# Gated causal linear attention block with layer norm and ternary weights

A Trainium2 kernel in raw Bass for eight cores, and a series of changes to it. Each change is traced through the code, then its result is given.

The kernel handles 4096 rows in four passes of 1024, each with 160 matmul groups: V projection, Q and K projection, then gate and output projection. Attention units run in slots beside the Q, K and first gate groups, using PSUM banks px, pa, po and pz, while the projections rotate through the three pj banks. Layer norm tiles for the next pass are normalised into xn and transposed into one of three big buffers, by tensor and scalar for the first two blocks of x and by DMA from sync for the rest. The buffers xln and xn share SBUF bytes with attention buffers. Explicit semaphores order all engines, and gpsimd streams weight chunks and stores y.

## The inputs

The reference program's inputs, by name, type and shape, before any split over the cores:

~~~text
L0_attn_x: float32 [8, 4096, 2048]
L0_attn_Wq: float32 [2048, 2048]
L0_attn_bq: float32 [2048]
L0_attn_Wk: float32 [2048, 2048]
L0_attn_bk: float32 [2048]
L0_attn_Wv: float32 [2048, 2048]
L0_attn_bv: float32 [2048]
L0_attn_Wo: float32 [2048, 2048]
L0_attn_bo: float32 [2048]
L0_ffn_W: float32 [2048, 2048]
L0_ffn_ln_w: float32 [2048]
L0_ffn_ln_b: float32 [2048]
~~~

## The kernel

This version passes the check below. Parts that the changes do not touch are left out, as marked.

~~~python
import numpy as np
import ml_dtypes
from contextlib import ExitStack
import concourse.bass as bass
import concourse.mybir as mybir
from concourse.bass_utils import run_bass_kernel_spmd
F32 = mybir.dt.float32
BF16 = mybir.dt.bfloat16
AF = mybir.ActivationFunctionType
ALU = mybir.AluOpType
AX = mybir.AxisListType.X
S = 4096
D = 2048
H = 16
T = 1024
NP = S // T
NT = D // 128
MT = T // 128
EPS_LN = 1e-5
EPS_AT = 1e-6
N_CORES = 8
NG = 160
QK0 = 32
FO0 = 96
NCHUNK = 20
LAST_SLOT = 69
NB = 3
VP = 258
VM = H // 2 * VP
HC = 129
SCALE_SLOT = 18
def tern_slot(hb):
    return 21 + 2 * hb
TERN_AT = {tern_slot(hb): hb for hb in range(32)}
C_AT = {tern_slot(8 * n + 7) + 2: n for n in range(4)}
B_AT = {tern_slot(8 * n + 7) + 3: n for n in range(4)}
def abs_step(a):
    return 16 + 2 * a if a < 8 else QK0 + 2 * (a - 8) + 1
ABS_AT = {abs_step(a): a for a in range(16)}
def ln_step(p, m):
    if p == 0:
        return 122 + 4 * m
    return 5 + 6 * m if m < 4 else 108 + 12 * (m - 4)
LN_AT = [{ln_step(p, m): (p + 1) * MT + m for m in range(MT)} if p + 1 < NP else {}
         for p in range(NP)]
def x_step(p, m):
    return ln_step(p, m) - (5 if p == 0 or m < 4 else 6 if m == 4 else 10)
X_AT = [{x_step(p, m): (p + 1) * MT + m for m in range(MT)} if p + 1 < NP else {}
        for p in range(NP)]
def of_fo(i):
    n, m = divmod(i - FO0, 16)
    return n, m % 8, m >= 8
def turn_of_banks():
    turn = []
    for g in range(NP * NG):
        turn.append(("g", g))
        t = g - QK0
        if t == SCALE_SLOT:
            turn.append(("scale", 0))
# ... lines 60 to 64 left out
TURN = turn_of_banks()
PLACE = {what: k for k, what in enumerate(TURN)}
def v_ones_col(h):
    return h // 2 * VP + h % 2 * 129
def unit(p, h, s):
    return (p * H + h) * 2 + s
def slot_units(t):
    hh, r = divmod(t - 1, 4)
    def head(h, s):
        return (h, s) if 0 <= h < H else None
    if r == 0:
        return head(hh - 2, 1), head(hh - 1, 0), None
    if r == 1:
        return None, None, head(hh - 1, 0)
    if r == 2:
        return head(hh - 1, 0), head(hh - 1, 1), None
    return None, None, head(hh - 1, 1)
def build_nc():
    nc = bass.Bass("TRN2", target_bir_lowering=False, dynamic_dma_scratch_size=8192)
    x_in = nc.dram_tensor("x", [S, D], F32, kind="ExternalInput")
    y_out = nc.dram_tensor("y", [S, D], F32, kind="ExternalOutput")
    wv_in = nc.dram_tensor("w_v", [4, 128, 8192], F32, kind="ExternalInput")
    wqk_in = nc.dram_tensor("w_qk", [8, 128, 8192], F32, kind="ExternalInput")
    wo_in = nc.dram_tensor("w_o", [4, 128, 8192], F32, kind="ExternalInput")
    wf_in = nc.dram_tensor("w_f", [4, 128, 8192], F32, kind="ExternalInput")
    bq_in = nc.dram_tensor("b_q", [128, NT], F32, kind="ExternalInput")
    bk_in = nc.dram_tensor("b_k", [128, NT], F32, kind="ExternalInput")
    bv_in = nc.dram_tensor("b_v", [128, D], F32, kind="ExternalInput")
    bo_in = nc.dram_tensor("b_o", [128, D], F32, kind="ExternalInput")
    lnw_in = nc.dram_tensor("lnw", [128, NT], F32, kind="ExternalInput")
    lnb_in = nc.dram_tensor("lnb", [128, NT], F32, kind="ExternalInput")
    identb_in = nc.dram_tensor("identb", [128, 128], BF16, kind="ExternalInput")
    maskb_in = nc.dram_tensor("maskb", [128, 128], BF16, kind="ExternalInput")
    wscf = nc.dram_tensor("wscf", [4, 128, 8192], BF16, kind="Internal")
    with ExitStack() as ctx:
        e_ = ctx.enter_context
        def sb(name, shape, dt, cx=None):
            return (cx or ctx).enter_context(nc.sbuf_tensor(name, shape, dt))
# ... lines 103 to 131 left out
        with ExitStack() as cx:
            tf = [sb(f"tf{i}", [128, 512], F32, cx) for i in range(2)]
            to = [sb(f"to{i}", [128, 512], F32, cx) for i in range(2)]
            with ExitStack() as cy:
                qh = [sb(f"qh{i}", [128, T], BF16, cy) for i in range(2)]
                kh = [sb(f"kh{i}", [128, T], BF16, cy) for i in range(2)]
                ktok = [sb(f"ktok{i}", [128, 512], BF16, cy) for i in range(4)]
                am = [sb(f"am{i}", [128, 512], BF16, cy) for i in range(2)]
                otok = [sb(f"otok{i}", [128, 512], BF16, cy) for i in range(4)]
                ch = sb("ch", [128, 3 * HC], F32, cy)
                kvb = [sb(f"kvb{i}", [128, 4 * HC], BF16, cy) for i in range(2)]
                c3 = sb("c3", [128, 512], F32, cy)
            with ExitStack() as cy:
                xln = [sb(f"xln{i}", [128, D], F32, cy) for i in range(2)]
                xn = [sb(f"xn{i}", [128, D], BF16, cy) for i in range(2)]
                big = [sb(f"big{i}", [128, MT * VM], BF16, cy) for i in range(2)]
                with ExitStack() as cz:
# ... lines 149 to 154 left out
        pj = [e_(nc.psum_tensor(f"pj{i}", [128, 512], F32)) for i in range(NB)]
        px = [e_(nc.psum_tensor(f"px{i}", [128, 512], F32)) for i in range(2)]
        pa = e_(nc.psum_tensor("pa", [128, 512], F32))
        po = e_(nc.psum_tensor("po", [128, 512], F32))
        pz = e_(nc.psum_tensor("pz", [128, 512], F32))
        pxt = [t.ap().bitcast(BF16) for t in px]
        ptr = pxt + [t.ap().bitcast(BF16) for t in (pa, po)]
        def sem(name):
            return e_(nc.semaphore(name))
        s_id = sem("id")
        s_ini = sem("ini")
        s_w = [[sem(f"w{i}_{j}") for j in range(4)] for i in range(3)]
        s_x = [sem(f"x{i}") for i in range(4)]
        s_xt = [sem(f"xt{i}") for i in range(2)]
        s_xr = [sem(f"xr{i}") for i in range(4)]
        s_ys = [sem(f"ys{i}") for i in range(4)]
        s_br = [sem(f"br{i}") for i in range(2)]
        s_kt = [sem(f"kt{i}") for i in range(4)]
        s_ot = [sem(f"ot{i}") for i in range(4)]
        s_stg = [sem(f"stg{i}") for i in range(2)]
        s_wst = [sem(f"wst{i}") for i in range(2)]
        s_mm = sem("mm")
        s_scl = sem("scl")
        s_tr = sem("tr")
        s_cmm = sem("cmm")
        s_bmm = sem("bmm")
        s_a = sem("a")
        s_kv = sem("kv")
        s_out = sem("out")
        s_aseq = sem("aseq")
        s_evq = sem("evq")
        s_silu = sem("silu")
        s_abs = sem("abs")
        s_wp = sem("wp")
        s_xc = sem("xc")
        s_c3 = sem("c3")
        s_cb = sem("cb")
# ... lines 192 to 197 left out
        s_lnb = sem("lnb")
        s_kq = sem("kq")
        s_vev = sem("vev")
        s_fev = sem("fev")
        s_oev = sem("oev")
        s_yd = sem("yd")
        s_am = sem("am")
        s_ch = sem("ch")
        s_st = sem("st")
        s_nrm = sem("nrm")
        s_bn = sem("bn")
        s_xn = sem("xn")
        s_ter = sem("ter")
        s_wsum = sem("wsum")
        s_thr = sem("thr")
        INI_ALL = 5 * 16
        def xbuf(p):
            return big[(2 * p) % 3]
        def vbuf(p):
            return big[(2 * p + 1) % 3]
        def outs(p, h, s):
            return bass.AP(vbuf(p), s * 4 * VM + h * 128,
                           [[MT * VM, 128], [VM, 4], [1, 128]])
        def kv_out(u, j):
            if j < 3:
                return px[u % 2][:, j * HC:(j + 1) * HC]
            return pz[:, u % 2 * HC:(u % 2 + 1) * HC]
        def o_out(j):
            if j < 3:
                return po[:, j * HC:(j + 1) * HC]
            return pz[:, 2 * HC:3 * HC]
        def blocks(ap):
            return ap.rearrange("p (j c) -> p j c", c=128)
        block = e_(nc.Block())
        @block.sync
        def _(sync):
            def load_first(m):
                if m >= 4:
                    sync.wait_ge(s_xn, m - 3)
                sync.dma_start(out=xfirst[m % 4][:, :],
                               in_=x_in[m * 128:(m + 1) * 128, :]
                               ).then_inc(s_x[m % 4], 16)
            def load_x(g):
                p, m = divmod(g, MT)
                if m == (0 if p == 1 else 4):
                    sync.wait_ge(s_nrm, p * 32)
                    for b in range(4):
                        sync.wait_ge(s_ot[b], 16 * 8 * p)
                sync.wait_ge(s_xn, g - 1)
                sync.dma_start(out=xln[g % 2][:, :],
                               in_=x_in[g * 128:(g + 1) * 128, :]
                               ).then_inc(s_x[g % 2], 16)
            def transpose_x(g):
                p, m = divmod(g, MT)
                if m == 0:
                    sync.wait_ge(s_mm, (p - 1) * NG)
                sync.wait_ge(s_xn, g + 1)
                sync.dma_start_transpose(
                    out=xbuf(p)[:, 0:NT * T].rearrange(
                        "p (i t) -> p i t", t=T)[:, :, m * 128:(m + 1) * 128],
                    in_=xn[g % 2][:, :]).then_inc(s_xt[g % 2], 16)
            def load_bias(p, e):
                k = p * 8 + e
                if 2 <= e < 6:
                    sync.wait_ge(s_vev, p * 32 + (e - 1) * 8)
                elif e >= 6:
                    sync.wait_ge(s_oev, p * 32 + (e - 5) * 8)
                elif p > 0:
                    sync.wait_ge(s_oev, (p - 1) * 32 + (e + 3) * 8)
                src = (bv_in, bo_in)[e // 4]
                n = e % 4
                sync.dma_start(
                    out=brow[k % 2][:, :],
                    in_=src[:, n * 512:(n + 1) * 512]
                    ).then_inc(s_br[k % 2], 16)
            def transpose_k(u, p, h, s):
                sync.wait_ge(s_kq, p * 64 + h * 4 + 2 + s + 1)
                if u >= 4:
                    sync.wait_ge(s_kv, u - 3)
                sync.dma_start_transpose(out=blocks(ktok[u % 4][:, :]),
                                         in_=kh[h % 2][:, s * 512:(s + 1) * 512]
                                         ).then_inc(s_kt[u % 4], 16)
            def transpose_out(u, p, h, s):
                sync.wait_ge(s_nrm, u + 1)
                sync.dma_start_transpose(out=outs(p, h, s), in_=otok[u % 4][:, :]
                                         ).then_inc(s_ot[u % 4], 16)
            def load_piece(k):
                n, q = divmod(k % 16, 4)
                if k < 2:
                    sync.wait_ge(s_xn, MT)
                elif k < 18:
                    sync.wait_ge(s_abs, k - 1)
                else:
                    sync.wait_ge(s_wst[k % 2], 16 * ((k - 16) // 2))
                sync.dma_start(out=stg[k % 2][:, :],
                               in_=wf_in[n, :, q * D:(q + 1) * D]
                               ).then_inc(s_stg[k % 2], 16)
            def store_piece(b):
                n, q = divmod(b, 4)
                sync.wait_ge(s_wp, 2 * b + 2)
                sync.dma_start(out=wscf[n, :, q * D:(q + 1) * D],
                               in_=wpr[b % 2][:, 0:D]
                               ).then_inc(s_wst[b % 2], 16)
            def ternary(i):
                t = i - QK0
                if i == 13:
                    sync.wait_ge(s_mm, 12)
                    load_piece(0)
                    load_piece(1)
                if i - 1 in ABS_AT:
                    load_piece(ABS_AT[i - 1] + 2)
                if t - 1 in TERN_AT and TERN_AT[t - 1] % 2 == 1:
                    store_piece(TERN_AT[t - 1] // 2)
                if t - 2 in TERN_AT and TERN_AT[t - 2] % 2 == 1:
                    b = TERN_AT[t - 2] // 2
                    if b < 14:
                        load_piece(b + 18)
            load_first(0)
            load_first(1)
            load_bias(0, 0)
            sync.wait_ge(s_w[0][1], 16)
            load_first(2)
            sync.wait_ge(s_w[0][2], 16)
            load_first(3)
            load_bias(0, 1)
            for m in range(4, MT):
                load_first(m)
            for p in range(NP):
                for i in range(NG):
                    if QK0 <= i <= QK0 + LAST_SLOT:
                        t = i - QK0
                        z = slot_units(t)[0]
                        if z:
                            transpose_out(unit(p, *z), p, *z)
                        if i < FO0 and t % 4 >= 2:
                            transpose_k(unit(p, t // 4, t % 2), p, t // 4, t % 2)
                    if p == 0:
                        ternary(i)
                    if i in (8, 16, 24, 32):
                        load_bias(p, i // 8 + 1)
                    if i in X_AT[p]:
                        load_x(X_AT[p][i])
                    if i - 2 in LN_AT[p] and p > 0:
                        transpose_x(LN_AT[p][i - 2])
                    if i < FO0:
                        continue
                    n, m, o = of_fo(i)
                    if o and m == 7:
                        if n < 2:
                            load_bias(p, 6 + n)
                        elif p + 1 < NP:
                            load_bias(p + 1, n - 2)
        @block.gpsimd
        def _(gpsimd):
            def load_chunk(c):
                p, ci = divmod(c, NCHUNK)
                sl = c % 3
                if c >= 3:
                    gpsimd.wait_ge(s_mm, 8 * (c - 2))
                if ci < 4:
                    src = wv_in[ci, :, :]
                elif ci < 12:
                    src = wqk_in[ci - 4, :, :]
                elif ci % 2 == 0:
                    n = (ci - 12) // 2
                    src = wscf[n, :, :]
                    if p == 0:
                        gpsimd.wait_ge(s_wst[0], 16 * (2 * n + 2))
                        gpsimd.wait_ge(s_wst[1], 16 * (2 * n + 2))
                else:
                    src = wo_in[(ci - 12) // 2, :, :]
                for j in range(4):
                    gpsimd.dma_start(out=ring[sl][:, j * D:(j + 1) * D],
                                     in_=src[:, j * D:(j + 1) * D]
                                     ).then_inc(s_w[sl][j], 16)
            def store_y(k):
                pn, m = divmod(k, 8)
                p, n = divmod(pn, 4)
                g = p * MT + m
                gpsimd.wait_ge(s_yd, k + 1)
                gpsimd.dma_start(
                    out=y_out[g * 128:(g + 1) * 128, n * 512:(n + 1) * 512],
                    in_=xy[k % 4][:, :]).then_inc(s_ys[k % 4], 16)
            load_chunk(0)
            gpsimd.wait_ge(s_xn, 5)
            load_chunk(1)
            gpsimd.wait_ge(s_mm, 6)
            load_chunk(2)
            for p in range(NP):
                for i in range(NG):
                    c = p * NCHUNK + (i + 1) // 8 + 2
                    if i % 8 == 7 and c < NP * NCHUNK:
                        load_chunk(c)
                    k = p * NG + i - 1
                    if k > FO0 and (k % NG == NG - 1 or i - 1 >= FO0):
                        n, m, o = of_fo(k % NG)
                        if o:
                            store_y((k // NG * 4 + n) * 8 + m)
            store_y(NP * 32 - 1)
            for i in range(4):
                gpsimd.wait_ge(s_ys[i], 16 * (NP * 32 // 4))
        @block.scalar
        def _(scalar):
            chain = 0
            def chained(i):
                nonlocal chain
                chain += 1
                i.then_inc(s_aseq, 1)
                scalar.wait_ge(s_aseq, chain)
            def ln_rs(g):
                i = g % 2
                p, m = divmod(g, MT)
                r2c = (p % 2) * MT + m
                scalar.wait_ge(s_bn, g + 1)
                chained(scalar.activation(lst[i][:, 0:1], mv[i][:, 1:2], AF.Ln,
                                          bias=eps_ln[:, :]))
                scalar.activation(lst[i][:, 1:2], lst[i][:, 0:1], AF.Exp, scale=-0.5
                                  ).then_inc(s_r, 1)
                chained(scalar.activation(lst[i][:, 2:3], lst[i][:, 0:1], AF.Exp,
                                          scale=-1.0))
                chained(scalar.activation(lst[i][:, 3:4], mv[i][:, 1:2], AF.Ln,
                                          bias=eps_ln[:, :], scale=lst[i][:, 2:3]))
                scalar.activation(r2[:, r2c:r2c + 1], lst[i][:, 3:4], AF.Exp,
                                  scale=-0.5).then_inc(s_r2, 1)
            def evict_qk(p, t):
                h, r = divmod(t, 4)
                j = p * 64 + t
                b = (bq, bk)[r // 2]
                scalar.wait_ge(s_mm, p * NG + QK0 + t + 1)
                bank = pj[PLACE["g", p * NG + QK0 + t] % NB]
                if j >= 2:
                    scalar.wait_ge(s_kq, j - 1)
                if p > 0 and t < 2:
                    scalar.wait_ge(s_yd, p * 32)
# ... lines 432 to 435 left out
            def state_first(u, h):
                if u % 2 == 1:
                    scalar.wait_ge(s_st, u)
                elif u >= 32:
                    scalar.wait_ge(s_st, u - 30)
                if u >= 2:
                    scalar.wait_ge(s_out, u - 1)
                scalar.copy(kvb[u % 2][:, 0:HC], state[:, h * HC:(h + 1) * HC]
                            ).then_inc(s_s0, 1)
            def state_rest(u):
                scalar.wait_ge(s_ch, u + 1)
                scalar.copy(kvb[u % 2][:, HC:4 * HC], ch[:, :]).then_inc(s_s13, 1)
            def attention(p, t):
                _, a, kv = slot_units(t)
                if a:
                    state_first(unit(p, *a), a[0])
                if kv:
                    state_rest(unit(p, *kv))
            def silu(p, n, m):
                j = (p * 4 + n) * 8 + m
                scalar.wait_ge(s_fev, j + 1)
                if j >= 8:
                    scalar.wait_ge(s_yd, j - 7)
                scalar.activation(sg[m][:, :], tf[j % 2][:, :], AF.Silu
                                  ).then_inc(s_silu, 1)
            def abs_piece(a):
                scalar.wait_ge(s_stg[a % 2], 16 * (a // 2 + 1))
                scalar.activation(stg[a % 2][:, :], stg[a % 2][:, :], AF.Abs,
                                  accum_out=wstat[:, a:a + 1]).then_inc(s_abs, 1)
            def weigh_piece(hb):
                b = hb // 2
                scalar.wait_ge(s_ter, hb + 1)
                for i in range(2):
                    c0 = (hb % 2) * 1024 + i * 512
                    k = (2 * hb + i) % 16
                    last = scalar.activation(
                        wpr[b % 2][:, c0:c0 + 512],
                        tern[b % 4][:, c0:c0 + 512], AF.Copy, scale=lnw[:, k:k + 1])
                last.then_inc(s_wp, 1)
            def ternary(i):
                t = i - QK0
                if i in ABS_AT:
                    abs_piece(ABS_AT[i])
                if t - 1 in TERN_AT:
                    weigh_piece(TERN_AT[t - 1])
                if t in C_AT:
                    n = C_AT[t]
                    scalar.wait_ge(s_cmm, n + 1)
                    if n > 0:
                        scalar.wait_ge(s_bmm, n)
                    scalar.copy(c3[0:3, :], pj[PLACE["c", n] % NB][0:3, :]
                                ).then_inc(s_c3, 1)
                if t in B_AT:
                    n = B_AT[t]
                    scalar.wait_ge(s_bmm, n + 1)
                    scalar.copy(c_b[:, n * 512:(n + 1) * 512],
                                pj[PLACE["b", n] % NB][:, :]).then_inc(s_cb, 1)
            def load_xr(p, n, m):
                k = (p * 4 + n) * 8 + m
                if k >= 4:
                    scalar.wait_ge(s_ys[k % 4], 16 * (k // 4))
                g = p * MT + m
                scalar.dma_start(out=xy[k % 4][:, :],
                               in_=x_in[g * 128:(g + 1) * 128, n * 512:(n + 1) * 512]
                               ).then_inc(s_xr[k % 4], 16)
            def copy_x(m):
                p = m // MT
                for half in range(2):
                    scalar.wait_ge(s_tr, 2 * m + half + 1)
                    last = scalar.copy(
                        xbuf(p)[:, 0:NT * T].rearrange("p (i t) -> p i t", t=T)[
                            :, half * 8:half * 8 + 8,
                            m % MT * 128:(m % MT + 1) * 128],
                        blocks(ptr[(2 * m + half) % 4][:, :]))
                last.then_inc(s_xc, 1)
            scalar.dma_start(out=identb[:, :], in_=identb_in[:, :]).then_inc(s_id, 16)
            scalar.dma_start(out=maskb[:, :], in_=maskb_in[:, :]).then_inc(s_ini, 16)
            scalar.dma_start(out=bq[:, :], in_=bq_in[:, :]).then_inc(s_ini, 16)
            scalar.dma_start(out=bk[:, :], in_=bk_in[:, :]).then_inc(s_ini, 16)
            scalar.dma_start(out=lnw[:, :], in_=lnw_in[:, :]).then_inc(s_ini, 16)
# ... lines 516 to 526 left out
            for p in range(NP):
                for i in range(NG):
# ... lines 529 to 533 left out
                    if i >= FO0:
                        n, m, o = of_fo(i)
                        if not o:
                            silu(p, n, m)
                    if p == 0:
                        ternary(i)
                    if i in LN_AT[p]:
                        ln_rs(LN_AT[p][i])
                    if i - 3 in LN_AT[p] and p == 0:
                        copy_x(LN_AT[p][i - 3])
                    if i >= FO0:
                        if not o and m < 4:
                            load_xr(p, n, m)
                        if o and 2 <= m < 6:
                            load_xr(p, n, m + 2)
        @block.vector
        def _(vector):
            chain = 0
            def chained(i):
                nonlocal chain
                chain += 1
                i.then_inc(s_vseq, 1)
                vector.wait_ge(s_vseq, chain)
# ... lines 557 to 571 left out
            def ln_apply(g):
                i = g % 2
                xs = xfirst[g % 4] if g < MT else xln[i]
                vector.wait_ge(s_r, g + 1)
                if g == MT:
                    vector.wait_ge(s_cb, 4)
                if 2 <= g < 2 * MT + 2:
                    vector.wait_ge(s_tr, 2 * (g - 1))
                elif g >= 2 * MT + 2:
                    vector.wait_ge(s_xt[i], 16 * ((g - 2 * MT) // 2))
                vector.tensor_scalar(xn[i][:, :], xs[:, :], mv[i][:, 0:1],
                                     lst[i][:, 1:2], ALU.subtract, ALU.mult
                                     ).then_inc(s_xn, 1)
            def evict_v(p, n, m):
                k = p * 8 + n
                vector.wait_ge(s_mm, p * NG + n * 8 + m + 1)
                if m == 0:
                    vector.wait_ge(s_br[k % 2], 16 * (k // 2 + 1))
                dst = bass.AP(vbuf(p), m * VM + n * 2 * VP,
                              [[MT * VM, 128], [VP, 2], [130, 2], [1, 128]])
                def heads(ap):
                    return ap.rearrange("p (a b c) -> p a b c", b=2, c=128)
                vector.tensor_tensor(dst, heads(pj[PLACE["g", p * NG + n * 8 + m] % NB][:, :]),
                                     heads(brow[k % 2][:, :]), ALU.add).then_inc(s_vev, 1)
            def ones_v(p):
                vector.wait_ge(s_mm, p * NG + 1)
                vector.memset(bass.AP(vbuf(p), 128,
                                      [[MT * VM, 128], [VM, MT], [VP, H // 2], [1, 2]]), 1.0)
            def finish_qk(p, t):
                h, r = divmod(t, 4)
                s = r % 2
                u = unit(p, h, s)
                j = p * 64 + t
                dst = (qh, kh)[r // 2][h % 2]
                vector.wait_ge(s_evq, j + 1)
                if u >= 4:
                    vector.wait_ge(s_out if r < 2 else s_kv, u - 3)
                vector.scalar_tensor_tensor(
                    dst[:, s * 512:(s + 1) * 512], ee[j % 2][:, :], 1.0,
                    er[j % 2][:, :], ALU.min, ALU.add).then_inc(s_kq, 1)
            def mask(u):
                vector.wait_ge(s_a, u + 1)
                if u >= 2:
                    vector.wait_ge(s_out, u - 1)
                vector.tensor_tensor(
                    blocks(am[u % 2][:, :]), blocks(pa[:, :]),
                    maskb[:, :].unsqueeze(1).broadcast_to([128, 4, 128]),
                    ALU.mult).then_inc(s_am, 1)
            def states(u, h):
                st = state[:, h * HC:(h + 1) * HC]
                vector.wait_ge(s_kv, u + 1)
                if u > 0:
                    vector.wait_ge(s_s13, u)
                    vector.wait_ge(s_st, u)
                chained(vector.tensor_tensor(ch[:, 0:HC], st, kv_out(u, 0), ALU.add))
                chained(vector.tensor_tensor(ch[:, HC:2 * HC], ch[:, 0:HC],
                                             kv_out(u, 1), ALU.add))
                vector.tensor_tensor(ch[:, 2 * HC:3 * HC], ch[:, HC:2 * HC],
                                     kv_out(u, 2), ALU.add).then_inc(s_ch, 1)
                vector.wait_ge(s_ch, u + 1)
                vector.wait_ge(s_s0, u + 1)
                vector.tensor_tensor(st, ch[:, 2 * HC:3 * HC], kv_out(u, 3), ALU.add
                                     ).then_inc(s_st, 1)
            def normalise(u, h):
                zc, vc = (128, 0) if h % 2 == 0 else (0, 1)
                first = po[:, 0:3 * HC].rearrange("p (j c) -> p j c", c=HC)
                z, r = zi[0], zi[1]
                vector.wait_ge(s_out, u + 1)
                vector.tensor_scalar(z[:, 0:3], first[:, :, zc], EPS_AT, None, ALU.add)
                chained(vector.tensor_scalar(z[:, 3:4], o_out(3)[:, zc:zc + 1], EPS_AT,
                                             None, ALU.add))
                chained(vector.reciprocal(r[:, :], z[:, :]))
                if u >= 4:
                    vector.wait_ge(s_ot[u % 4], 16 * (u // 4))
                vector.tensor_tensor(
                    blocks(otok[u % 4][:, 0:384]), first[:, :, vc:vc + 128],
                    r[:, 0:3].unsqueeze(2).broadcast_to([128, 3, 128]), ALU.mult)
                vector.tensor_scalar(otok[u % 4][:, 384:512], o_out(3)[:, vc:vc + 128],
                                     r[:, 3:4], None, ALU.mult).then_inc(s_nrm, 1)
            def attention(p, t):
                z, a, kv = slot_units(t)
                if z:
                    normalise(unit(p, *z), z[0])
                if a:
                    mask(unit(p, *a))
                if kv:
                    states(unit(p, *kv), kv[0])
            def split_lnb():
                part = lnb3[:, :].rearrange("p (i c) -> p i c", c=3)
                rest = [lnr[:, 0:NT], lnr[:, NT:2 * NT]]
                chained(vector.tensor_copy(part[:, :, 0], lnb[:, :]))
                chained(vector.tensor_tensor(rest[0], lnb[:, :], part[:, :, 0],
                                             ALU.subtract))
                chained(vector.tensor_copy(part[:, :, 1], rest[0]))
                chained(vector.tensor_tensor(rest[1], rest[0], part[:, :, 1],
                                             ALU.subtract))
                vector.tensor_copy(part[:, :, 2], rest[1]).then_inc(s_lnb, 1)
            def threshold():
                vector.wait_ge(s_abs, 16)
                vector.reduce_sum(wsum[:, :], wstat[:, :], axis=AX).then_inc(s_wsum, 1)
            def threshold_out():
                tot = pj[PLACE["scale", 0] % NB]
                vector.wait_ge(s_scl, 1)
                vector.tensor_scalar(thr[:, 0:1], tot[:, 0:1], 0.5 / (D * D), None,
                                     ALU.mult)
                vector.tensor_scalar(thr[:, 1:2], tot[:, 0:1], -0.5 / (D * D), None,
                                     ALU.mult).then_inc(s_thr, 1)
            def ternary(hb):
                b = hb // 2
                k = 16 + b
                c0 = (hb % 2) * 1024
                t = tern[b % 4][:, c0:c0 + 1024]
                w = stg[k % 2][:, c0:c0 + 1024]
                vector.wait_ge(s_stg[k % 2], 16 * (k // 2 + 1))
                vector.wait_ge(s_thr, 1)
                if b >= 4:
                    vector.wait_ge(s_cmm, b // 4)
                    vector.wait_ge(s_wp, hb - 7)
                chained(vector.tensor_scalar(t, w, thr[:, 1:2], None, ALU.is_lt))
                vector.scalar_tensor_tensor(t, w, thr[:, 0:1], t, ALU.is_gt,
                                            ALU.subtract).then_inc(s_ter, 1)
            def evict_f(p, n, m):
                j = (p * 4 + n) * 8 + m
                i = FO0 + n * 16 + m
                vector.wait_ge(s_mm, p * NG + i + 1)
                if j >= 2:
                    vector.wait_ge(s_silu, j - 1)
# ... lines 699 to 707 left out
            def evict_o(p, n, m):
                j = (p * 4 + n) * 8 + m
                i = FO0 + n * 16 + 8 + m
                k = p * 8 + 4 + n
                vector.wait_ge(s_mm, p * NG + i + 1)
                if m == 0:
                    vector.wait_ge(s_br[k % 2], 16 * (k // 2 + 1))
# ... lines 715 to 721 left out
                chained(vector.tensor_tensor(to[j % 2][:, :], to[j % 2][:, :],
                                             sg[m][:, :], ALU.mult))
                vector.wait_ge(s_xr[j % 4], 16 * (j // 4 + 1))
                vector.tensor_tensor(xy[j % 4][:, :], to[j % 2][:, :], xy[j % 4][:, :],
                                     ALU.add).then_inc(s_yd, 1)
# ... lines 727 to 737 left out
            for p in range(NP):
                for i in range(NG):
# ... lines 740 to 742 left out
                    if p == 0 and i + 3 < MT:
                        ln_apply(i + 3)
                    if p == 0 and i == QK0:
                        vector.wait_ge(s_ini, INI_ALL)
                        split_lnb()
                    if i == 0:
                        ones_v(p)
                    if i < QK0:
                        evict_v(p, i // 8, i % 8)
                    if t == 0 and 0 < p < NP - 1:
                        for b in range(2):
                            vector.wait_ge(s_xt[b], 16 * ((p - 1) * 4 + 2))
                    if 0 <= t <= LAST_SLOT:
                        attention(p, t)
                    if QK0 <= i < FO0:
                        finish_qk(p, t)
                    if i >= FO0:
                        n, m, o = of_fo(i)
                        if o:
# ... lines 762 to 776 left out
        def _(tensor):
            def take_bank(what):
                k = PLACE[what]
                if k >= NB:
# ... lines 781 to 787 left out
                    else:
# ... lines 789 to 791 left out
                        elif i < FO0:
                            tensor.wait_ge(s_evq, p * 64 + i - QK0 + 1)
                        elif (i - FO0) % 16 < 8:
                            tensor.wait_ge(
# ... lines 796 to 800 left out
            def wait_chunk(c, j):
                tensor.wait_ge(s_w[c % 3][j], 16 * (c // 3 + 1))
            def rows(p, i, c, src, m):
                bank = take_bank(("g", p * NG + i))
                for k in range(NT):
# ... lines 806 to 809 left out
                    last = tensor.matmul(
                        bank[:, :], src(k, m), ring[c % 3][:, k * 512:(k + 1) * 512],
                        start=(k == 0), stop=(k == NT - 1))
                last.then_inc(s_mm, 1)
            def columns(p, h, r, c):
                bank = take_bank(("g", p * NG + QK0 + h * 4 + r))
# ... lines 816 to 818 left out
                for k in range(NT):
                    if h % 2 == 0 and r % 2 == 0 and k % 8 == 0:
                        wait_chunk(c, r + k // 8)
                    last = tensor.matmul(
                        bank[:, :],
                        ring[c % 3][:, base + k * 256:base + k * 256 + 128],
                        x[:, k * T + tok:k * T + tok + 512],
                        start=(k == 0), stop=(k == NT - 1))
                last.then_inc(s_mm, 1)
            def scores(u, p, h, s):
                q, k = qh[h % 2], kh[h % 2]
                tensor.wait_ge(s_kq, p * 64 + h * 4 + 2 + s + 1)
                if u > 0:
                    tensor.wait_ge(s_am, u)
                for j in range(4):
                    c0 = s * 512 + j * 128
                    last = tensor.matmul(pa[:, j * 128:(j + 1) * 128],
                                         k[:, c0:c0 + 128], q[:, c0:c0 + 128],
                                         start=True, stop=True)
                last.then_inc(s_a, 1)
            def outer(u, p, h, s):
                tensor.wait_ge(s_kt[u % 4], 16 * (u // 4 + 1))
                if u >= 2:
                    tensor.wait_ge(s_st, u - 1)
                if u > 0:
                    tensor.wait_ge(s_nrm, u)
                for j in range(4):
                    v0 = (s * 4 + j) * VM + v_ones_col(h)
                    last = tensor.matmul(kv_out(u, j),
                                         ktok[u % 4][:, j * 128:(j + 1) * 128],
                                         vbuf(p)[:, v0:v0 + HC],
                                         start=True, stop=True)
                last.then_inc(s_kv, 1)
            def outputs(u, p, h, s):
                q = qh[h % 2]
                tensor.wait_ge(s_am, u + 1)
                tensor.wait_ge(s_s0, u + 1)
                tensor.wait_ge(s_s13, u + 1)
                tensor.wait_ge(s_st, u + 1)
                for j in range(4):
                    c0 = s * 512 + j * 128
# ... lines 860 to 863 left out
                    last = tensor.matmul(o_out(j), am[u % 2][:, j * 128:(j + 1) * 128],
                                         vbuf(p)[:, v0:v0 + HC],
                                         start=False, stop=True)
                last.then_inc(s_out, 1)
            def attention(p, t):
                z, a, kv = slot_units(t)
                if z:
                    outputs(unit(p, *z), p, *z)
                if a:
                    scores(unit(p, *a), p, *a)
                if kv:
                    outer(unit(p, *kv), p, *kv)
            def ternary(t):
                if t == SCALE_SLOT:
                    bank = take_bank(("scale", 0))
                    tensor.wait_ge(s_wsum, 1)
                    tensor.matmul(bank[:, 0:1], ones_f[:, :], wsum[:, :],
                                  start=True, stop=True).then_inc(s_scl, 1)
                if t in C_AT:
                    n = C_AT[t]
                    bank = take_bank(("c", n))
                    tensor.wait_ge(s_ter, 8 * n + 8)
                    tensor.wait_ge(s_lnb, 1)
                    for k in range(NT):
                        c0 = (k % 4) * 512
                        last = tensor.matmul(bank[0:3, :], lnb3[:, k * 3:(k + 1) * 3],
                                             tern[k // 4][:, c0:c0 + 512],
                                             start=(k == 0), stop=(k == NT - 1))
                    last.then_inc(s_cmm, 1)
                if t in B_AT:
                    n = B_AT[t]
                    bank = take_bank(("b", n))
                    tensor.wait_ge(s_c3, n + 1)
                    tensor.matmul(bank[:, :], ones_f[0:3, :], c3[0:3, :],
                                  start=True, stop=True).then_inc(s_bmm, 1)
            def transpose_x(m):
                tensor.wait_ge(s_xn, m + 1)
                if m >= 2:
                    tensor.wait_ge(s_xc, m - 1)
                for half in range(2):
                    bank = ptr[(2 * m + half) % 4]
                    for k in range(8):
                        c0 = (half * 8 + k) * 128
                        last = tensor.transpose(bank[:, k * 128:(k + 1) * 128],
                                                xn[m % 2][:, c0:c0 + 128],
                                                identb[:, :])
                    last.then_inc(s_tr, 1)
            tensor.wait_ge(s_vini, 1)
            tensor.wait_ge(s_id, 16)
            transpose_x(0)
            for p in range(NP):
                def xtile(k, m):
                    c0 = k * T + m * 128
                    return xbuf(p)[:, c0:c0 + 128]
                def otile(k, m):
                    c0 = m * VM + k * 128
                    return vbuf(p)[:, c0:c0 + 128]
                for i in range(NG):
                    t = i - QK0
                    c = p * NCHUNK + i // 8
                    if i < MT:
                        if p == 0:
                            tensor.wait_ge(s_xc, i + 1)
                        elif p == 1:
                            tensor.wait_ge(s_xc, MT + i + 1)
                        else:
                            g = (p - 2) * MT + i
                            tensor.wait_ge(s_xt[g % 2], 16 * (g // 2 + 1))
                    if i == QK0 + 4:
                        tensor.wait_ge(s_vev, (p + 1) * 32)
                    if i == FO0 + 8:
                        tensor.wait_ge(s_ot[0], 16 * 8 * (p + 1))
                        tensor.wait_ge(s_ot[2], 16 * 8 * (p + 1))
                    if i == FO0 + 12:
                        tensor.wait_ge(s_ot[1], 16 * 8 * (p + 1))
                        tensor.wait_ge(s_ot[3], 16 * 8 * (p + 1))
                    if i < QK0:
                        rows(p, i, c, xtile, i % 8)
                    elif i < FO0:
                        columns(p, t // 4, t % 4, c)
                    elif of_fo(i)[2]:
                        rows(p, i, c, otile, i % 8)
                    else:
                        rows(p, i, c, xtile, i % 8)
                    if 0 <= t <= LAST_SLOT:
                        attention(p, t)
                    if p == 0:
                        ternary(t)
                        if i - 3 in LN_AT[p]:
                            transpose_x(LN_AT[p][i - 3])
    return nc
_NC_CACHE = {}
def _get_nc():
    if "nc" not in _NC_CACHE:
        _NC_CACHE["nc"] = build_nc()
    return _NC_CACHE["nc"]
def kernel(L0_attn_x, L0_attn_Wq, L0_attn_bq, L0_attn_Wk, L0_attn_bk,
# ... lines 961 to 964 left out
    def colmajor16(v):
        return np.ascontiguousarray(
            np.asarray(v, dtype=np.float32).reshape(NT, 128).T)
    def tiles(w, width):
        w = np.asarray(w, dtype=np.float32).reshape(NT, 128, D // width, width)
        return np.ascontiguousarray(w.transpose(2, 1, 0, 3)).reshape(
            D // width, 128, NT * width)
    def row(v):
        return np.ascontiguousarray(np.tile(
            np.asarray(v, dtype=np.float32).reshape(1, D), (128, 1)))
# ... lines 975 to 998 left out
~~~

## The check

Each version is built for the chip and then run in the instruction-level simulator with its race detector on. The run must end, and the outputs must be finite and agree with the reference within bounds. A version can fail by a data race (a PSUM bank conflict among them), a semaphore race, a deadlock, NaN or inf, wrong values, a read of memory that it has not written, or a refusal by the build. The simulator fills memory that was never written with NaN and refuses most reads of bytes that still belong to an earlier tile.

## Change 1, to the kernel above

~~~diff
--- before.py
+++ after.py
@@ -43,6 +43,13 @@
     return 5 + 6 * m if m < 4 else 108 + 12 * (m - 4)
 LN_AT = [{ln_step(p, m): (p + 1) * MT + m for m in range(MT)} if p + 1 < NP else {}
          for p in range(NP)]
+def by_dma(g):
+    return g >= 2 * MT and g % MT < 4
+def nth(g):
+    if g < 2 * MT:
+        return g
+    p, m = divmod(g, MT)
+    return (p - 2) * 4 + m if m < 4 else 2 * MT + (p - 2) * 4 + m - 4
 def x_step(p, m):
     return ln_step(p, m) - (5 if p == 0 or m < 4 else 6 if m == 4 else 10)
 X_AT = [{x_step(p, m): (p + 1) * MT + m for m in range(MT)} if p + 1 < NP else {}
@@ -255,7 +262,7 @@
                 sync.dma_start_transpose(
                     out=xbuf(p)[:, 0:NT * T].rearrange(
                         "p (i t) -> p i t", t=T)[:, :, m * 128:(m + 1) * 128],
-                    in_=xn[g % 2][:, :]).then_inc(s_xt[g % 2], 16)
+                    in_=xn[g % 2][:, :]).then_inc(s_xt[nth(g) % 2], 16)
             def load_bias(p, e):
                 k = p * 8 + e
                 if 2 <= e < 6:
@@ -337,7 +344,7 @@
                         load_bias(p, i // 8 + 1)
                     if i in X_AT[p]:
                         load_x(X_AT[p][i])
-                    if i - 2 in LN_AT[p] and p > 0:
+                    if i - 2 in LN_AT[p] and by_dma(LN_AT[p][i - 2]):
                         transpose_x(LN_AT[p][i - 2])
                     if i < FO0:
                         continue
@@ -500,13 +507,14 @@
                                ).then_inc(s_xr[k % 4], 16)
             def copy_x(m):
                 p = m // MT
+                q = nth(m)
                 for half in range(2):
-                    scalar.wait_ge(s_tr, 2 * m + half + 1)
+                    scalar.wait_ge(s_tr, 2 * q + half + 1)
                     last = scalar.copy(
                         xbuf(p)[:, 0:NT * T].rearrange("p (i t) -> p i t", t=T)[
                             :, half * 8:half * 8 + 8,
                             m % MT * 128:(m % MT + 1) * 128],
-                        blocks(ptr[(2 * m + half) % 4][:, :]))
+                        blocks(ptr[(2 * q + half) % 4][:, :]))
                 last.then_inc(s_xc, 1)
             scalar.dma_start(out=identb[:, :], in_=identb_in[:, :]).then_inc(s_id, 16)
             scalar.dma_start(out=maskb[:, :], in_=maskb_in[:, :]).then_inc(s_ini, 16)
@@ -539,7 +547,7 @@
                         ternary(i)
                     if i in LN_AT[p]:
                         ln_rs(LN_AT[p][i])
-                    if i - 3 in LN_AT[p] and p == 0:
+                    if i - 3 in LN_AT[p] and not by_dma(LN_AT[p][i - 3]):
                         copy_x(LN_AT[p][i - 3])
                     if i >= FO0:
                         if not o and m < 4:
@@ -575,10 +583,12 @@
                 vector.wait_ge(s_r, g + 1)
                 if g == MT:
                     vector.wait_ge(s_cb, 4)
-                if 2 <= g < 2 * MT + 2:
-                    vector.wait_ge(s_tr, 2 * (g - 1))
-                elif g >= 2 * MT + 2:
-                    vector.wait_ge(s_xt[i], 16 * ((g - 2 * MT) // 2))
+                if g >= 2:
+                    k = nth(g - 2)
+                    if by_dma(g - 2):
+                        vector.wait_ge(s_xt[k % 2], 16 * (k // 2 + 1))
+                    else:
+                        vector.wait_ge(s_tr, 2 * (k + 1))
                 vector.tensor_scalar(xn[i][:, :], xs[:, :], mv[i][:, 0:1],
                                      lst[i][:, 1:2], ALU.subtract, ALU.mult
                                      ).then_inc(s_xn, 1)
@@ -751,7 +761,7 @@
                         evict_v(p, i // 8, i % 8)
                     if t == 0 and 0 < p < NP - 1:
                         for b in range(2):
-                            vector.wait_ge(s_xt[b], 16 * ((p - 1) * 4 + 2))
+                            vector.wait_ge(s_xt[b], 16 * 2 * p)
                     if 0 <= t <= LAST_SLOT:
                         attention(p, t)
                     if QK0 <= i < FO0:
@@ -897,11 +907,12 @@
                     tensor.matmul(bank[:, :], ones_f[0:3, :], c3[0:3, :],
                                   start=True, stop=True).then_inc(s_bmm, 1)
             def transpose_x(m):
+                q = nth(m)
                 tensor.wait_ge(s_xn, m + 1)
-                if m >= 2:
-                    tensor.wait_ge(s_xc, m - 1)
+                if q >= 2:
+                    tensor.wait_ge(s_xc, q - 1)
                 for half in range(2):
-                    bank = ptr[(2 * m + half) % 4]
+                    bank = ptr[(2 * q + half) % 4]
                     for k in range(8):
                         c0 = (half * 8 + k) * 128
                         last = tensor.transpose(bank[:, k * 128:(k + 1) * 128],
@@ -924,11 +935,12 @@
                     if i < MT:
                         if p == 0:
                             tensor.wait_ge(s_xc, i + 1)
-                        elif p == 1:
-                            tensor.wait_ge(s_xc, MT + i + 1)
                         else:
-                            g = (p - 2) * MT + i
-                            tensor.wait_ge(s_xt[g % 2], 16 * (g // 2 + 1))
+                            k = nth(p * MT + i)
+                            if by_dma(p * MT + i):
+                                tensor.wait_ge(s_xt[k % 2], 16 * (k // 2 + 1))
+                            else:
+                                tensor.wait_ge(s_xc, k + 1)
                     if i == QK0 + 4:
                         tensor.wait_ge(s_vev, (p + 1) * 32)
                     if i == FO0 + 8:
@@ -949,8 +961,8 @@
                         attention(p, t)
                     if p == 0:
                         ternary(t)
-                        if i - 3 in LN_AT[p]:
-                            transpose_x(LN_AT[p][i - 3])
+                    if i - 3 in LN_AT[p] and not by_dma(LN_AT[p][i - 3]):
+                        transpose_x(LN_AT[p][i - 3])
     return nc
 _NC_CACHE = {}
 def _get_nc():
~~~

From the third block of x on, the change leaves tiles 0 to 3 with transpose_x on sync and moves tiles 4 to 7 to tensor transposes and copy_x, numbered by nth. Two things are to be checked: whether each wait on s_xt, s_tr and s_xc names the count its own tile produces, and whether the ptr banks are free of attention data at each tensor transpose.

Tensor takes tiles 0 to 15, 20 to 23 and 28 to 31, which `nth` numbers 0 to 23. The DMA tiles 16 to 19 and 24 to 27 become 0 to 7. DMA tile k is arrival k // 2 + 1 on s_xt[k % 2]; tensor tile q leaves `s_tr` at 2 * (q + 1) and `s_xc` at q + 1. `ln_apply(22)` needs tile 20, k = 16, and waits for `s_tr` 34. `ln_apply(26)` needs tile 24, k = 4, and waits for 48 on s_xt[0]. Vector's slot-0 wait asks 32 in pass 1 and 64 in pass 2, two and four arrivals. Each wait names its own tile.

The new tensor transposes stand at steps 111, 123, 135 and 147; attention's last slot is step 101. At steps 104 and 108 tensor waits for all four `s_ot` at 16 * 8 * (p + 1). Each `transpose_out` waited for `s_nrm`, and each `outputs` for `s_am` and `s_st`, so mask, states and normalise have read pa, px and po. Between tiles, `s_xc` >= q - 1 frees the banks of tile q - 2. The banks are free.

Verdict: it passes the check.

Result: the version passed the check.

## Change 2, to the kernel above

~~~diff
--- before.py
+++ after.py
@@ -23,7 +23,7 @@
 QK0 = 32
 FO0 = 96
 NCHUNK = 20
-LAST_SLOT = 69
+LAST_SLOT = 68
 NB = 3
 VP = 258
 VM = H // 2 * VP
@@ -38,15 +38,9 @@
     return 16 + 2 * a if a < 8 else QK0 + 2 * (a - 8) + 1
 ABS_AT = {abs_step(a): a for a in range(16)}
 def ln_step(p, m):
-    if p == 0:
-        return 122 + 4 * m
-    return 5 + 6 * m if m < 4 else 108 + 12 * (m - 4)
+    return 122 + 4 * m if p == 0 else 108 + 6 * m
 LN_AT = [{ln_step(p, m): (p + 1) * MT + m for m in range(MT)} if p + 1 < NP else {}
          for p in range(NP)]
-def x_step(p, m):
-    return ln_step(p, m) - (5 if p == 0 or m < 4 else 6 if m == 4 else 10)
-X_AT = [{x_step(p, m): (p + 1) * MT + m for m in range(MT)} if p + 1 < NP else {}
-        for p in range(NP)]
 def of_fo(i):
     n, m = divmod(i - FO0, 16)
     return n, m % 8, m >= 8
@@ -69,7 +63,7 @@
 def unit(p, h, s):
     return (p * H + h) * 2 + s
 def slot_units(t):
-    hh, r = divmod(t - 1, 4)
+    hh, r = divmod(t, 4)
     def head(h, s):
         return (h, s) if 0 <= h < H else None
     if r == 0:
@@ -238,11 +232,10 @@
                                in_=x_in[m * 128:(m + 1) * 128, :]
                                ).then_inc(s_x[m % 4], 16)
             def load_x(g):
-                p, m = divmod(g, MT)
-                if m == (0 if p == 1 else 4):
-                    sync.wait_ge(s_nrm, p * 32)
+                if g % MT == 0:
+                    sync.wait_ge(s_nrm, g // MT * 32)
                     for b in range(4):
-                        sync.wait_ge(s_ot[b], 16 * 8 * p)
+                        sync.wait_ge(s_ot[b], 16 * 8 * (g // MT))
                 sync.wait_ge(s_xn, g - 1)
                 sync.dma_start(out=xln[g % 2][:, :],
                                in_=x_in[g * 128:(g + 1) * 128, :]
@@ -298,6 +291,14 @@
                 sync.dma_start(out=wscf[n, :, q * D:(q + 1) * D],
                                in_=wpr[b % 2][:, 0:D]
                                ).then_inc(s_wst[b % 2], 16)
+            def load_xr(p, n, m):
+                k = (p * 4 + n) * 8 + m
+                if k >= 4:
+                    sync.wait_ge(s_ys[k % 4], 16 * (k // 4))
+                g = p * MT + m
+                sync.dma_start(out=xy[k % 4][:, :],
+                               in_=x_in[g * 128:(g + 1) * 128, n * 512:(n + 1) * 512]
+                               ).then_inc(s_xr[k % 4], 16)
             def ternary(i):
                 t = i - QK0
                 if i == 13:
@@ -335,13 +336,17 @@
                         ternary(i)
                     if i in (8, 16, 24, 32):
                         load_bias(p, i // 8 + 1)
-                    if i in X_AT[p]:
-                        load_x(X_AT[p][i])
-                    if i - 2 in LN_AT[p] and p > 0:
-                        transpose_x(LN_AT[p][i - 2])
                     if i < FO0:
                         continue
                     n, m, o = of_fo(i)
+                    if not o and m < 4:
+                        load_xr(p, n, m)
+                    if o and 2 <= m < 6:
+                        load_xr(p, n, m + 2)
+                    if i + 5 in LN_AT[p]:
+                        load_x(LN_AT[p][i + 5])
+                    if i - 2 in LN_AT[p] and p > 0:
+                        transpose_x(LN_AT[p][i - 2])
                     if o and m == 7:
                         if n < 2:
                             load_bias(p, 6 + n)
@@ -490,14 +495,6 @@
                     scalar.wait_ge(s_bmm, n + 1)
                     scalar.copy(c_b[:, n * 512:(n + 1) * 512],
                                 pj[PLACE["b", n] % NB][:, :]).then_inc(s_cb, 1)
-            def load_xr(p, n, m):
-                k = (p * 4 + n) * 8 + m
-                if k >= 4:
-                    scalar.wait_ge(s_ys[k % 4], 16 * (k // 4))
-                g = p * MT + m
-                scalar.dma_start(out=xy[k % 4][:, :],
-                               in_=x_in[g * 128:(g + 1) * 128, n * 512:(n + 1) * 512]
-                               ).then_inc(s_xr[k % 4], 16)
             def copy_x(m):
                 p = m // MT
                 for half in range(2):
@@ -541,11 +538,6 @@
                         ln_rs(LN_AT[p][i])
                     if i - 3 in LN_AT[p] and p == 0:
                         copy_x(LN_AT[p][i - 3])
-                    if i >= FO0:
-                        if not o and m < 4:
-                            load_xr(p, n, m)
-                        if o and 2 <= m < 6:
-                            load_xr(p, n, m + 2)
         @block.vector
         def _(vector):
             chain = 0
@@ -749,9 +741,6 @@
                         ones_v(p)
                     if i < QK0:
                         evict_v(p, i // 8, i % 8)
-                    if t == 0 and 0 < p < NP - 1:
-                        for b in range(2):
-                            vector.wait_ge(s_xt[b], 16 * ((p - 1) * 4 + 2))
                     if 0 <= t <= LAST_SLOT:
                         attention(p, t)
                     if QK0 <= i < FO0:
~~~

The change moves attention one slot earlier, places every later layer norm in the output phase, issues load_xr from sync, and drops vector's s_xt wait. Two things are to be checked: whether every transpose_x read of xn is ordered before attention writes the same bytes, and whether no s_ys wait in load_xr holds back sync work on which that store depends.

Tiles for the next pass are transposed at steps 125 to 153 on tensor in pass 0, and at steps 110 to 152 on sync afterwards. Before rows 0 to 7 of the next pass tensor waits for each tile: `s_xc` up to 16 in pass 1, then both `s_xt` up to 64 in pass 2 and 128 in pass 3. `evict_v` waits for the `s_mm` counts of those rows, and `evict_qk` on scalar for counts above p * NG + QK0. The first attention unit is at slot 4, so the reads of xn are over before its bytes are reused.

`load_xr` number k waits for store k - 4, whose `evict_o` stands two steps back, four at the start of a new n within the pass, or 100 at the start of a later pass. That eviction needs an earlier `load_xr` and a bias row issued at step 24, 32, 111 or 127, before its outputs begin at 104, 120, 136 or 152. Layer norm on vector up to there needs `load_x` from five steps before each norm and, after pass 0, a `transpose_x` from ten or more before. All of it precedes the waiting `load_xr` on sync.

Verdict: it passes the check.

Result: the version passed the check.

## Change 3, on top of change 2

~~~diff
--- before.py
+++ after.py
@@ -129,7 +129,7 @@
             with ExitStack() as cy:
                 qh = [sb(f"qh{i}", [128, T], BF16, cy) for i in range(2)]
                 kh = [sb(f"kh{i}", [128, T], BF16, cy) for i in range(2)]
-                ktok = [sb(f"ktok{i}", [128, 512], BF16, cy) for i in range(4)]
+                ktok = [sb(f"ktok{i}", [128, 512], BF16, cy) for i in range(2)]
                 am = [sb(f"am{i}", [128, 512], BF16, cy) for i in range(2)]
                 otok = [sb(f"otok{i}", [128, 512], BF16, cy) for i in range(4)]
                 ch = sb("ch", [128, 3 * HC], F32, cy)
@@ -163,7 +163,6 @@
         s_xr = [sem(f"xr{i}") for i in range(4)]
         s_ys = [sem(f"ys{i}") for i in range(4)]
         s_br = [sem(f"br{i}") for i in range(2)]
-        s_kt = [sem(f"kt{i}") for i in range(4)]
         s_ot = [sem(f"ot{i}") for i in range(4)]
         s_stg = [sem(f"stg{i}") for i in range(2)]
         s_wst = [sem(f"wst{i}") for i in range(2)]
@@ -172,6 +171,7 @@
         s_tr = sem("tr")
         s_cmm = sem("cmm")
         s_bmm = sem("bmm")
+        s_kt = sem("kt")
         s_a = sem("a")
         s_kv = sem("kv")
         s_out = sem("out")
@@ -195,6 +195,7 @@
         s_fev = sem("fev")
         s_oev = sem("oev")
         s_yd = sem("yd")
+        s_kft = sem("kft")
         s_am = sem("am")
         s_ch = sem("ch")
         s_st = sem("st")
@@ -263,13 +264,6 @@
                     out=brow[k % 2][:, :],
                     in_=src[:, n * 512:(n + 1) * 512]
                     ).then_inc(s_br[k % 2], 16)
-            def transpose_k(u, p, h, s):
-                sync.wait_ge(s_kq, p * 64 + h * 4 + 2 + s + 1)
-                if u >= 4:
-                    sync.wait_ge(s_kv, u - 3)
-                sync.dma_start_transpose(out=blocks(ktok[u % 4][:, :]),
-                                         in_=kh[h % 2][:, s * 512:(s + 1) * 512]
-                                         ).then_inc(s_kt[u % 4], 16)
             def transpose_out(u, p, h, s):
                 sync.wait_ge(s_nrm, u + 1)
                 sync.dma_start_transpose(out=outs(p, h, s), in_=otok[u % 4][:, :]
@@ -325,17 +319,14 @@
                 load_first(m)
             for p in range(NP):
                 for i in range(NG):
-                    if QK0 <= i <= QK0 + LAST_SLOT:
-                        t = i - QK0
-                        z = slot_units(t)[0]
-                        if z:
-                            transpose_out(unit(p, *z), p, *z)
-                        if i < FO0 and t % 4 >= 2:
-                            transpose_k(unit(p, t // 4, t % 2), p, t // 4, t % 2)
                     if p == 0:
                         ternary(i)
                     if i in (8, 16, 24, 32):
                         load_bias(p, i // 8 + 1)
+                    if QK0 <= i <= QK0 + LAST_SLOT:
+                        z = slot_units(i - QK0)[0]
+                        if z:
+                            transpose_out(unit(p, *z), p, *z)
                     if i < FO0:
                         continue
                     n, m, o = of_fo(i)
@@ -597,10 +588,18 @@
                 dst = (qh, kh)[r // 2][h % 2]
                 vector.wait_ge(s_evq, j + 1)
                 if u >= 4:
-                    vector.wait_ge(s_out if r < 2 else s_kv, u - 3)
+                    vector.wait_ge(s_a, u - 3)
+                    if r < 2:
+                        vector.wait_ge(s_out, u - 3)
                 vector.scalar_tensor_tensor(
                     dst[:, s * 512:(s + 1) * 512], ee[j % 2][:, :], 1.0,
                     er[j % 2][:, :], ALU.min, ALU.add).then_inc(s_kq, 1)
+            def k_tokens(u):
+                vector.wait_ge(s_kt, u + 1)
+                if u >= 2:
+                    vector.wait_ge(s_kv, u - 1)
+                vector.tensor_copy(ktok[u % 2][:, :], pxt[u % 2][:, 0:512]
+                                   ).then_inc(s_kft, 1)
             def mask(u):
                 vector.wait_ge(s_a, u + 1)
                 if u >= 2:
@@ -645,7 +644,9 @@
                 if z:
                     normalise(unit(p, *z), z[0])
                 if a:
-                    mask(unit(p, *a))
+                    u = unit(p, *a)
+                    k_tokens(u)
+                    mask(u)
                 if kv:
                     states(unit(p, *kv), kv[0])
             def split_lnb():
@@ -817,6 +818,13 @@
             def scores(u, p, h, s):
                 q, k = qh[h % 2], kh[h % 2]
                 tensor.wait_ge(s_kq, p * 64 + h * 4 + 2 + s + 1)
+                if u >= 2:
+                    tensor.wait_ge(s_st, u - 1)
+                for j in range(4):
+                    c0 = s * 512 + j * 128
+                    last = tensor.transpose(pxt[u % 2][:, j * 128:(j + 1) * 128],
+                                            k[:, c0:c0 + 128], identb[:, :])
+                last.then_inc(s_kt, 1)
                 if u > 0:
                     tensor.wait_ge(s_am, u)
                 for j in range(4):
@@ -826,15 +834,13 @@
                                          start=True, stop=True)
                 last.then_inc(s_a, 1)
             def outer(u, p, h, s):
-                tensor.wait_ge(s_kt[u % 4], 16 * (u // 4 + 1))
-                if u >= 2:
-                    tensor.wait_ge(s_st, u - 1)
+                tensor.wait_ge(s_kft, u + 1)
                 if u > 0:
                     tensor.wait_ge(s_nrm, u)
                 for j in range(4):
                     v0 = (s * 4 + j) * VM + v_ones_col(h)
                     last = tensor.matmul(kv_out(u, j),
-                                         ktok[u % 4][:, j * 128:(j + 1) * 128],
+                                         ktok[u % 2][:, j * 128:(j + 1) * 128],
                                          vbuf(p)[:, v0:v0 + HC],
                                          start=True, stop=True)
                 last.then_inc(s_kv, 1)
~~~

The change replaces transpose_k on sync with tensor transposes into pxt inside scores and a vector copy, k_tokens, into two ktok buffers. Two things are to be checked: whether pxt[u % 2] is written, copied and reused by outer only after its earlier readers finish, and whether finish_qk's wait on s_a covers every read of the kh half it overwrites.

`scores(u)` waits for `s_st` >= u - 1 before its four transposes. That count is made by the last add of `states(u - 2)`, which follows three ordered adds, so every attention read of px[u % 2] is over; the `s_xc` waits before rows 0 to 7 of passes 0 and 1 cover copy_x. `k_tokens` waits for `s_kt` >= u + 1, raised by the last transpose, and `outer(u)` waits for `s_kft` >= u + 1 before it overwrites the bank. ktok[u % 2] was last read by `outer(u - 2)`, covered by `s_kv` >= u - 1. Unit (h, 0) is scored at slot 4h + 4, while the outer and states of u - 2 stand at 4h + 1; for (h, 1) the slots are 4h + 6 and 4h + 3. No wait points forward.

For r >= 2, `finish_qk` overwrites the kh half used by unit u - 4. Its readers are the transposes and score matmuls of `scores(u - 4)`; `outer` reads ktok and vbuf, not kh. `s_a` rises with the last score matmul, and the Trainium skill ("TensorE: Matmul & The Clock Gate") has matmuls complete in program order. `s_a` >= u - 3 therefore covers both.

Verdict: it passes the check.

Result: the version passed the check.

## Change 4, to the kernel above

~~~diff
--- before.py
+++ after.py
@@ -38,13 +38,11 @@
     return 16 + 2 * a if a < 8 else QK0 + 2 * (a - 8) + 1
 ABS_AT = {abs_step(a): a for a in range(16)}
 def ln_step(p, m):
-    if p == 0:
-        return 122 + 4 * m
-    return 5 + 6 * m if m < 4 else 108 + 12 * (m - 4)
+    return 122 + 4 * m if p == 0 else 108 + 6 * m
 LN_AT = [{ln_step(p, m): (p + 1) * MT + m for m in range(MT)} if p + 1 < NP else {}
          for p in range(NP)]
 def x_step(p, m):
-    return ln_step(p, m) - (5 if p == 0 or m < 4 else 6 if m == 4 else 10)
+    return ln_step(p, m) - (5 if p == 0 else 6 if m == 0 else 10)
 X_AT = [{x_step(p, m): (p + 1) * MT + m for m in range(MT)} if p + 1 < NP else {}
         for p in range(NP)]
 def of_fo(i):
@@ -69,7 +67,7 @@
 def unit(p, h, s):
     return (p * H + h) * 2 + s
 def slot_units(t):
-    hh, r = divmod(t - 1, 4)
+    hh, r = divmod(t, 4)
     def head(h, s):
         return (h, s) if 0 <= h < H else None
     if r == 0:
@@ -238,24 +236,14 @@
                                in_=x_in[m * 128:(m + 1) * 128, :]
                                ).then_inc(s_x[m % 4], 16)
             def load_x(g):
-                p, m = divmod(g, MT)
-                if m == (0 if p == 1 else 4):
-                    sync.wait_ge(s_nrm, p * 32)
+                if g % MT == 0:
+                    sync.wait_ge(s_nrm, g // MT * 32)
                     for b in range(4):
-                        sync.wait_ge(s_ot[b], 16 * 8 * p)
+                        sync.wait_ge(s_ot[b], 16 * 8 * (g // MT))
                 sync.wait_ge(s_xn, g - 1)
                 sync.dma_start(out=xln[g % 2][:, :],
                                in_=x_in[g * 128:(g + 1) * 128, :]
                                ).then_inc(s_x[g % 2], 16)
-            def transpose_x(g):
-                p, m = divmod(g, MT)
-                if m == 0:
-                    sync.wait_ge(s_mm, (p - 1) * NG)
-                sync.wait_ge(s_xn, g + 1)
-                sync.dma_start_transpose(
-                    out=xbuf(p)[:, 0:NT * T].rearrange(
-                        "p (i t) -> p i t", t=T)[:, :, m * 128:(m + 1) * 128],
-                    in_=xn[g % 2][:, :]).then_inc(s_xt[g % 2], 16)
             def load_bias(p, e):
                 k = p * 8 + e
                 if 2 <= e < 6:
@@ -335,13 +323,11 @@
                         ternary(i)
                     if i in (8, 16, 24, 32):
                         load_bias(p, i // 8 + 1)
-                    if i in X_AT[p]:
-                        load_x(X_AT[p][i])
-                    if i - 2 in LN_AT[p] and p > 0:
-                        transpose_x(LN_AT[p][i - 2])
                     if i < FO0:
                         continue
                     n, m, o = of_fo(i)
+                    if i in X_AT[p]:
+                        load_x(X_AT[p][i])
                     if o and m == 7:
                         if n < 2:
                             load_bias(p, 6 + n)
@@ -539,7 +525,7 @@
                         ternary(i)
                     if i in LN_AT[p]:
                         ln_rs(LN_AT[p][i])
-                    if i - 3 in LN_AT[p] and p == 0:
+                    if i - 3 in LN_AT[p]:
                         copy_x(LN_AT[p][i - 3])
                     if i >= FO0:
                         if not o and m < 4:
@@ -575,10 +561,8 @@
                 vector.wait_ge(s_r, g + 1)
                 if g == MT:
                     vector.wait_ge(s_cb, 4)
-                if 2 <= g < 2 * MT + 2:
+                if g >= 2:
                     vector.wait_ge(s_tr, 2 * (g - 1))
-                elif g >= 2 * MT + 2:
-                    vector.wait_ge(s_xt[i], 16 * ((g - 2 * MT) // 2))
                 vector.tensor_scalar(xn[i][:, :], xs[:, :], mv[i][:, 0:1],
                                      lst[i][:, 1:2], ALU.subtract, ALU.mult
                                      ).then_inc(s_xn, 1)
@@ -749,9 +733,6 @@
                         ones_v(p)
                     if i < QK0:
                         evict_v(p, i // 8, i % 8)
-                    if t == 0 and 0 < p < NP - 1:
-                        for b in range(2):
-                            vector.wait_ge(s_xt[b], 16 * ((p - 1) * 4 + 2))
                     if 0 <= t <= LAST_SLOT:
                         attention(p, t)
                     if QK0 <= i < FO0:
@@ -924,11 +905,8 @@
                     if i < MT:
                         if p == 0:
                             tensor.wait_ge(s_xc, i + 1)
-                        elif p == 1:
-                            tensor.wait_ge(s_xc, MT + i + 1)
                         else:
-                            g = (p - 2) * MT + i
-                            tensor.wait_ge(s_xt[g % 2], 16 * (g // 2 + 1))
+                            tensor.wait_ge(s_xc, p * MT + i + 1)
                     if i == QK0 + 4:
                         tensor.wait_ge(s_vev, (p + 1) * 32)
                     if i == FO0 + 8:
@@ -949,8 +927,8 @@
                         attention(p, t)
                     if p == 0:
                         ternary(t)
-                        if i - 3 in LN_AT[p]:
-                            transpose_x(LN_AT[p][i - 3])
+                    if i - 3 in LN_AT[p]:
+                        transpose_x(LN_AT[p][i - 3])
     return nc
 _NC_CACHE = {}
 def _get_nc():
~~~

The change moves attention one slot earlier, places every later layer norm in the output phase, and has tensor and copy_x transpose all x tiles, removing sync's transpose_x. Two things are to be checked: whether px, pa and po hold no live attention data when tensor's transpose_x writes ptr, and whether s_tr and s_xc order xn reuse without the s_xt waits.

The last attention unit, (15, 1), is at slot 68, step 100. Tensor's transposes stand at steps 125 to 153 in pass 0 and 111 to 153 later. Between them, at steps 104 and 108, tensor waits for all four `s_ot` at 16 * 8 * (p + 1), which is 32 units a pass. Each `transpose_out` waited for `s_nrm`, and each `outputs` for `s_am` and `s_st` at u + 1, so pa, px and po have been read. In the next pass tensor waits for `s_xc` up to p * 8 + 8 before row 7, ahead of scores at step 36.

Tile m leaves `s_tr` at 2 * (m + 1). `ln_apply(g)` waits for 2 * (g - 1), both halves of tile g - 2, the previous user of xn[g % 2]. `copy_x` now runs for every later tile, leaving `s_xc` at m + 1, and bank reuse waits for m - 1. The next pass's `evict_v` waits for `s_mm` of rows issued behind those `s_xc` waits, so vector's attention writes follow the last read of xn. The order stands without `s_xt`.

Verdict: it passes the check.

Result: the version passed the check.

## Change 5, to the kernel above

~~~diff
--- before.py
+++ after.py
@@ -342,6 +342,8 @@
                     if i < FO0:
                         continue
                     n, m, o = of_fo(i)
+                    if i in X_AT[p]:
+                        load_x(X_AT[p][i])
                     if o and m == 7:
                         if n < 2:
                             load_bias(p, 6 + n)
@@ -539,7 +541,7 @@
                         ternary(i)
                     if i in LN_AT[p]:
                         ln_rs(LN_AT[p][i])
-                    if i - 3 in LN_AT[p] and p == 0:
+                    if i - 3 in LN_AT[p]:
                         copy_x(LN_AT[p][i - 3])
                     if i >= FO0:
                         if not o and m < 4:
~~~

The change adds a load_x call on sync for X_AT steps from FO0 on, and runs copy_x on scalar after LN_AT steps in every pass. Two things are to be checked: whether each x tile is loaded into xln once, with s_x counting as its waiters expect, and whether s_tr reaches the count that every copy_x call waits for.

In pass 0 `x_step` gives 117 + 4 * m, so every entry of X_AT[0] lies beyond FO0 = 96. The call `load_x(X_AT[p][i])` above `if i < FO0:` remains, and the new one stands below it, so step 117 issues `load_x(8)` twice. Both calls wait for `s_nrm` at 32, each `s_ot` at 128 and `s_xn` at 7; once the first has passed, the second passes too. Neither waits on s_x[0], which stands at 32 after tiles 0 and 4 and receives two increments of 16 for one tile. Both DMAs write all of xln[0]. The Trainium skill ("DMA: Bandwidth & Descriptors") says that DMAs on the same queue are not ordered in their writes and that only the completion semaphore orders them. The second write races with the first.

On tensor the loop's `transpose_x` call is under `if p == 0:`, and tiles 0 to 15 bring `s_tr` to 32. `copy_x(16)`, at step 8 of pass 1, would wait for 33 for ever. That second fault lies a pass later, so the double load is met first.

Verdict: it fails with a data race.

Result: the version failed with a data race.

~~~text
RaceCondition: Single-core race (core 0)
WRITE(xln0) without proper synchronization with prior op WRITE(xln0) that updates x0 to 48, but this WRITE only waited on x0 >= 32. Both are SDMA packets (numbered per (queue, engine) ring, over the whole run, in the order their producers registered them): prior is packets on HWDGE queue of SP (qSPDynamicHW) engines 0,1,2,3,4,5,6,7,8,9,10,11,12,13,14,15 (#127 on engine 0); current is packets on HWDGE queue of SP (qSPDynamicHW) engines 0,1,2,3,4,5,6,7,8,9,10,11,12,13,14,15 (#128 on engine 0): same ring (engine 0), but no packet from #127 up to (not including) #128 carries DMB or WB, and a bit o [cut]
[cut]
~~~

## Change 6, on top of change 1

~~~diff
--- before.py
+++ after.py
@@ -761,7 +761,7 @@
                         evict_v(p, i // 8, i % 8)
                     if t == 0 and 0 < p < NP - 1:
                         for b in range(2):
-                            vector.wait_ge(s_xt[b], 16 * 2 * p)
+                            vector.wait_ge(s_xt[b], 16 * ((p - 1) * 4 + 2))
                     if 0 <= t <= LAST_SLOT:
                         attention(p, t)
                     if QK0 <= i < FO0:
~~~

The change sets vector's wait on both s_xt semaphores, at slot 0 of the middle passes, to 16 * ((p - 1) * 4 + 2) in place of 16 * 2 * p. Two things are to be checked: whether the transposes sync has issued by then can bring s_xt to that value, and whether the value covers every DMA read of xn before attention reuses those bytes.

In the version it starts from, `by_dma` selects tiles 16 to 19 and 24 to 27, and `nth` alternates them over the two semaphores. Each s_xt gets four arrivals in the whole program, 64; LN_AT[3] is empty. In pass 1 the new expression gives 16 * 2 = 32, which tiles 16 to 19 supply. In pass 2 it gives 16 * 6 = 96. Sync issues tiles 24 to 27 at steps 7, 13, 19 and 25, s_xt[0] reaches 64, and no later instruction adds to it. Vector stops at slot 0.

Vector's `finish_qk` for that slot would raise `s_kq` to 129, so it stays at 128. Scalar's `evict_qk` at t = 2 waits for 129, leaving `s_evq` at 130. Tensor, with three pj banks, stops at t = 5 for `s_evq` 131. Sync's `transpose_k` waits for `s_kq` 131, and gpsimd's `load_chunk` for `s_mm` 360, which stands at 357.

As for coverage, all eight DMA reads of xn are complete at 64. The other 32 correspond to no read, and every engine is parked.

Verdict: it deadlocks.

Result: the version deadlocked.

~~~text
DeadlockException: Deadlock detected!
simulate(): machine quiescent with 5 timeline(s) still parked — deadlock:
  Core 0: DVE is stuck at I-7789 (EventSemaphore, just after kernel.py:604): xt0 (Sem118) is 64 and must be >= 96. Everything found on this core that adds to it has run; SP I-576 (DmaTransposeAnt, kernel.py:262) is the last in program order.
  Core 0: ACT is stuck at I-3228 (EventSemaphore, just before kernel.py:439): kq (Sem165) is 128 and must be >= 129. DVE I-7793 (TensorScalarPtr, kernel.py:619) would add 1, but comes 4 instructions after I-7789, where DVE is stuck; 127 more instructions would add to it.
[cut]
~~~
